# A change to a kernel

A Trainium2 kernel in raw Bass for eight cores. Each change is traced through the code before it is run; then its result is given, and at the end why.

## The inputs

From the reference program:

~~~python
kernel_name = 'mk_seq_postln_d1_jaxref_1024_5a8452'
~~~

The reference program's inputs, by name, type and shape, before any split over the cores:

~~~text
L0_attn_x: float32 [8, 4096, 1024]
L0_attn_Wq: float32 [1024, 1024]
L0_attn_Wk: float32 [1024, 1024]
L0_attn_Wv: float32 [1024, 2048]
L0_attn_Wg: float32 [1024, 2048]
L0_attn_gk_w1: float32 [1024, 16]
L0_attn_gk_w2: float32 [16, 1024]
L0_attn_gk_b2: float32 [1024]
L0_attn_g_norm_w: float32 [512]
L0_attn_Wo: float32 [2048, 1024]
L0_ffn_W_r: float32 [1024, 1024]
L0_ffn_W_k: float32 [1024, 1024]
L0_ffn_W_v: float32 [1024, 1024]
L0_ffn_mu_r: float32 [1024]
L0_ffn_mu_k: float32 [1024]
~~~

## The kernel

This version passes the check below. Parts that the changes do not touch are left out, as marked.

~~~python
import numpy as np
from contextlib import ExitStack
import concourse.bass as bass
import concourse.mybir as mybir
from concourse.bass_utils import run_bass_kernel_spmd
F32 = mybir.dt.float32
BF16 = mybir.dt.bfloat16
AF = mybir.ActivationFunctionType
ALU = mybir.AluOpType
L = 4096
D = 1024
T = 256
NT = L // T
EPS = 1e-5
LN16 = np.float32(np.log(16.0))
S116 = np.float32(1.0 / 16.0)
INV_D = float(1.0 / D)
def build_program():
    nc = bass.Bass("TRN2", target_bir_lowering=False)
    dt = nc.dram_tensor
    x_d = dt("x", [L, D], F32, kind="ExternalInput")
    xt_d = dt("xt", [NT, 128, 2048], F32, kind="ExternalInput")
    wv_d = dt("wv", [4, 128, 4096], F32, kind="ExternalInput")
    wg_d = dt("wg", [4, 128, 4096], F32, kind="ExternalInput")
# ... lines 25 to 44 left out
    with ExitStack() as ES:
        def sem(name):
            return ES.enter_context(nc.semaphore(name))
        def sems(name, n):
            return [sem(f"{name}{k}") for k in range(n)]
        ident = ES.enter_context(nc.sbuf_tensor("ident_s", [128, 128], BF16))
        gnw = ES.enter_context(nc.sbuf_tensor("gnw_s", [128, 4], F32))
        mur = ES.enter_context(nc.sbuf_tensor("mur_s", [128, 8], F32))
        muk = ES.enter_context(nc.sbuf_tensor("muk_s", [128, 8], F32))
        mhalf = ES.enter_context(nc.sbuf_tensor("mhalf", [128, 2], F32))
        with ExitStack() as P1:
            def sb(name, cols, dt_, rows=128):
                return P1.enter_context(nc.sbuf_tensor(name, [rows, cols], dt_))
            WV = sb("WV", 16384, BF16)
            WQ = sb("WQ", 8192, BF16)
            WK = sb("WK", 8192, BF16)
            WG = sb("WG", 16384, BF16)
            XT = [sb("XT0", 2048, BF16), sb("XT1", 2048, BF16)]
            F1 = sb("F1", 2048, F32)
            F2 = sb("F2", 2048, F32)
            SM = sb("SM", 2048, BF16)
            KS = sb("KS", 2048, BF16)
            S = sb("S", 4096, F32)
            V, SG = [None, None], [None, None]
            V[0], SG[0] = sb("V0", 4096, BF16), sb("SG0", 4096, BF16)
            QT = sb("QT", 2048, BF16)
            KT = sb("KT", 2048, BF16)
            PM = sb("PM", 1536, BF16)
            V[1], SG[1] = sb("V1", 4096, BF16), sb("SG1", 4096, BF16)
            SB = sb("SB", 4096, BF16)
            WS = sb("WS", 1024, F32)
            WSB = sb("WSB", 1024, BF16)
            SQJ = sb("SQJ", 1024, BF16)
# ... lines 78 to 82 left out
            EAC = [sb("EAC0", 8, F32), sb("EAC1", 8, F32), sb("EAC2", 8, F32)]
            ssq = sb("ssq", 8, F32)
            rln = sb("rln", 8, F32)
            rms = sb("rms", 8, F32)
        with ExitStack() as P2:
            def sb2(name, cols, dt_):
                return P2.enter_context(nc.sbuf_tensor(name, [128, cols], dt_))
            WO = sb2("WO", 16384, BF16)
# ... lines 91 to 93 left out
            OT = [sb2("OT0", 4096, BF16), sb2("OT1", 4096, BF16)]
            XB = [sb2("XB0", 2048, F32), sb2("XB1", 2048, F32)]
            U = [sb2("U0", 2048, F32), sb2("U1", 2048, F32), sb2("U2", 2048, F32)]
            SJ = sb2("SJ", 2048, BF16)
            ln1 = sb2("ln1", 16, F32)
            ln2 = sb2("ln2", 16, F32)
            YB = sb2("YB", 2048, BF16)
            YT = [sb2("YT0", 8 * 272, BF16), sb2("YT1", 8 * 272, BF16)]
            DY = sb2("DY", 2048, BF16)
            XR = sb2("XR", 2048, BF16)
            XK = sb2("XK", 2048, BF16)
            KA = sb2("KA", 2048, BF16)
            RK = sb2("RK", 1024, F32)
            SI = sb2("SI", 2048, F32)
            W = [sb2("W0", 2048, F32), sb2("W1", 2048, F32)]
        PX = [ES.enter_context(nc.psum_tensor(f"PX{k}", [128, 1024], F32)) for k in range(2)]
        PY = [ES.enter_context(nc.psum_tensor(f"PY{k}", [128, 1024], F32)) for k in range(2)]
        PR = [PY[0], PY[1], PX[0], PX[1]]
        s_cst, s_c2, s_gw = sem("s_cst"), sem("s_c2"), sem("s_gw")
        s_wv, s_wg, s_wq, s_wk = sems("s_wv", 4), sems("s_wg", 4), sems("s_wq", 2), sems("s_wk", 2)
        s_xt = sems("s_xt", 2)
        s_init = sem("s_init")
        s_wsl, s_wsm, s_wss, s_wcv = sem("s_wsl"), sem("s_wsm"), sem("s_wss"), sem("s_wcv")
        s_z1, s_z, s_vp, s_gp, s_qp, s_kp = sem("s_z1"), sem("s_z"), sem("s_vp"), sem("s_gp"), sem("s_qp"), sem("s_kp")
        s_a, s_o, s_kt, s_st = sem("s_a"), sem("s_o"), sem("s_kt"), sem("s_st")
        s_z1b, s_ez, s_ln, s_cum, s_em, s_eac, s_ep = (
            sem("s_z1b"), sem("s_ez"), sem("s_ln"), sem("s_cum"), sem("s_em"), sem("s_eac"), sem("s_ep"))
        s_va, s_vd, s_sg, s_qe, s_ke = sem("s_va"), sem("s_vd"), sem("s_sg"), sem("s_qe"), sem("s_ke")
        s_sta, s_mid = sem("s_sta"), sem("s_mid")
        s_pm, s_sq, s_rl, s_rr, s_og, s_ktc, s_su, s_sb = (
            sem("s_pm"), sem("s_sq"), sem("s_rl"), sem("s_rr"), sem("s_og"), sem("s_ktc"), sem("s_su"), sem("s_sb"))
        s_kst = sems("s_kst", 2)
# ... lines 126 to 134 left out
        def wait(E, s, v):
            if v > 0:
                E.wait_ge(s, v)
        YSLOT = {}
        for j in range(NT + 1):
            if j == 0:
                names = ["gk", "Z0", "Z1"]
            elif j == 1:
                names = ["gk", "Z0", "Z1", "kt0", "kt1", "st0", "st1", "st2", "st3", "A0", "A1", "o0", "o1", "o2", "o3"]
            elif j < NT:
                names = ["gk", "A0", "A1", "o0", "o1", "st0", "st1", "o2", "st2", "st3", "o3"]
            else:
                names = ["A0", "A1", "o0", "o1", "o2", "o3"]
            for nm in names:
                YSLOT[(j, nm)] = len(YSLOT) % 2
        def py(j, nm):
            return PY[YSLOT[(j, nm)]]
        def tensor_program(E):
            def tok_major(ps, w, xt, tb, half):
                for ng in range(2):
                    blk = half * 2 + ng
                    for kc in range(8):
                        mm = E.matmul(ps[:, ng * 512:(ng + 1) * 512],
                                      xt[:, kc * 256 + tb * 128:kc * 256 + tb * 128 + 128],
                                      w[:, blk * 4096 + kc * 512:blk * 4096 + kc * 512 + 512],
                                      start=(kc == 0), stop=(kc == 7))
                return mm
            def block_major(ps, w, xt, blk):
                for tb in range(2):
                    for kc in range(8):
                        mm = E.matmul(ps[:, tb * 512:(tb + 1) * 512],
                                      xt[:, kc * 256 + tb * 128:kc * 256 + tb * 128 + 128],
                                      w[:, blk * 4096 + kc * 512:blk * 4096 + kc * 512 + 512],
                                      start=(kc == 0), stop=(kc == 7))
                return mm
            def key_major(ps, w, sw, xt, half, first):
                if first:
                    E.wait_ge(sw[half], 16)
                for m4 in range(4):
                    for kc in range(8):
                        mm = E.matmul(ps[:, m4 * 256:(m4 + 1) * 256],
                                      w[:, half * 4096 + kc * 512 + m4 * 128:half * 4096 + kc * 512 + m4 * 128 + 128],
                                      xt[:, kc * 256:(kc + 1) * 256], start=(kc == 0), stop=(kc == 7))
                return mm
            def scores(j, s, hp):
                ps = py(j, f"A{hp}")
                whole = s in (0, NT - 1)
                E.wait_ge(s_qe, 2 * s + hp + 1)
                E.wait_ge(s_ke, 2 * s + hp + 1)
                for h2 in range(2):
                    for kc2 in range(2):
                        c = (hp * 4 + h2 * 2 + kc2) * 256
                        n = 256 if whole else 128
                        E.matmul(ps[:, h2 * 512 + 128:h2 * 512 + 128 + n], KT[:, c:c + 128], QT[:, c:c + n],
                                 start=(kc2 == 0), stop=(kc2 == 1))
                    for kc2 in range(2):
                        c = (hp * 4 + h2 * 2 + kc2) * 256
                        mm = E.matmul(ps[:, h2 * 512:h2 * 512 + 128], KT[:, c + 128:c + 256],
                                      QT[:, c + 128:c + 256], start=False, stop=(kc2 == 1),
                                      skip_group_check=True)
                mm.then_inc(s_a, 1)
            def chunk_out(j, s, h):
                ps = py(j, f"o{h}")
                E.wait_ge(s_pm, 2 * s + h // 2 + 1)
                if s > 0:
                    E.wait_ge(s_sb, 4 * (s - 1) + h + 1)
                v = V[s % 2]
                for tb in range(2):
                    if s > 0:
                        for kc2 in range(2):
                            c = 2 * h + kc2
                            E.matmul(ps[:, tb * 512:(tb + 1) * 512], QT[:, c * 256 + tb * 128:c * 256 + tb * 128 + 128],
                                     SB[:, c * 512:(c + 1) * 512], start=(kc2 == 0), stop=False)
                    for sk in range(tb + 1):
                        bi = (1, 2, 0)[tb + sk]
                        mm = E.matmul(ps[:, tb * 512:(tb + 1) * 512],
                                      PM[:, h * 384 + bi * 128:h * 384 + (bi + 1) * 128],
                                      v[:, sk * 2048 + h * 512:sk * 2048 + (h + 1) * 512],
                                      start=(s == 0 and sk == 0), stop=(sk == tb))
                mm.then_inc(s_o, 1)
            def half_out(j, s, u):
# ... lines 216 to 223 left out
                for h2 in range(2):
# ... lines 225 to 230 left out
                    mm = E.matmul(ps[:, h2 * 512:(h2 + 1) * 512],
                                  PM[:, h * 384 + (1 - tb) * 128:h * 384 + (1 - tb) * 128 + 128],
                                  v[:, tb * 2048 + h * 512:tb * 2048 + (h + 1) * 512], start=False, stop=True)
                mm.then_inc(s_o, 1)
            def key_transposes(hp):
                ps = py(1, f"kt{hp}")
                E.wait_ge(s_ke, hp + 1)
                for c4 in range(4):
                    for sk in range(2):
                        c = (hp * 4 + c4) * 256 + sk * 128
                        mm = E.matmul(ps[:, c4 * 256 + sk * 128:c4 * 256 + sk * 128 + 128], KT[:, c:c + 128],
                                      ident[:, :], start=True, stop=True)
                mm.then_inc(s_kt, 1)
            def first_state(h):
                ps = py(1, f"st{h}")
                E.wait_ge(s_ktc, h // 2 + 1)
                for kc2 in range(2):
                    for sk in range(2):
                        mm = E.matmul(ps[:, kc2 * 512:(kc2 + 1) * 512],
                                      KS[:, (2 * h + kc2) * 256 + sk * 128:(2 * h + kc2) * 256 + sk * 128 + 128],
                                      V[0][:, sk * 2048 + h * 512:sk * 2048 + (h + 1) * 512],
                                      start=(sk == 0), stop=(sk == 1))
                mm.then_inc(s_st, 1)
# ... lines 254 to 265 left out
            def low_rank(j):
                xt = XT[j % 2]
                E.wait_ge(s_xt[j % 2], 16 * (j // 2 + 1))
                for kc in range(8):
                    g = 32 * (kc % 4)
                    mm = E.matmul(py(j, "gk")[g:g + 32, 0:256], gw1[:, kc * 32:(kc + 1) * 32],
                                  xt[:, kc * 256:(kc + 1) * 256], start=(kc < 4), stop=(kc >= 4))
                mm.then_inc(s_z1, 1)
            def gate_logits(ps, half):
                for m4 in range(4):
                    m = half * 4 + m4
                    mm = E.matmul(ps[:, m4 * 256:(m4 + 1) * 256], gw2[:, m * 128:(m + 1) * 128],
                                  z1b[:, :], start=True, stop=True)
                mm.then_inc(s_z, 1)
            def v_unit(j, n):
                return tok_major(PX[n % 2], WV, XT[j % 2], n % 2, n // 2).then_inc(s_vp, 1)
            def g_unit(j, n):
                return tok_major(PX[n % 2], WG, XT[j % 2], n % 2, n // 2).then_inc(s_gp, 1)
            def q_unit(j, half):
                key_major(PX[half], WQ, s_wq, XT[j % 2], half, j == 0).then_inc(s_qp, 1)
            def k_unit(j, half):
                key_major(PX[half], WK, s_wk, XT[j % 2], half, j == 0).then_inc(s_kp, 1)
            def v_block(t, b):
                if b > 0:
                    E.wait_ge((s_vd, s_va)[t], b)
                block_major(PX[t], WV, XT[t], b).then_inc(s_vp, 1)
            def g_block(t, b):
                block_major(PX[t], WG, XT[t], b).then_inc(s_gp, 1)
            E.wait_ge(s_xt[0], 16)
            E.wait_ge(s_wv[0], 16)
            v_block(0, 0)
            E.wait_ge(s_xt[1], 16)
            v_block(1, 0)
            E.wait_ge(s_gw, 32)
            E.wait_ge(s_init, 2)
            low_rank(0)
            E.wait_ge(s_wv[1], 16)
            v_block(0, 1)
            E.wait_ge(s_z1b, 1)
            gate_logits(py(0, "Z0"), 0)
            gate_logits(py(0, "Z1"), 1)
            v_block(1, 1)
            E.wait_ge(s_wv[2], 16)
            v_block(0, 2)
            v_block(1, 2)
            E.wait_ge(s_wv[3], 16)
            v_block(0, 3)
            v_block(1, 3)
            for b in range(4):
                E.wait_ge(s_wg[b], 16)
                if b == 0:
                    E.wait_ge(s_vd, 4)
                else:
                    E.wait_ge(s_sg, 2 * b - 1)
                g_block(0, b)
                if b == 0:
                    E.wait_ge(s_va, 4)
                else:
                    E.wait_ge(s_sg, 2 * b)
                g_block(1, b)
            E.wait_ge(s_sg, 7)
            k_unit(0, 0)
            E.wait_ge(s_sg, 8)
            k_unit(0, 1)
            E.wait_ge(s_ez, 1)
            low_rank(1)
            E.wait_ge(s_z1b, 2)
            E.wait_ge(s_ez, 2)
            gate_logits(py(1, "Z0"), 0)
            gate_logits(py(1, "Z1"), 1)
            E.wait_ge(s_cst, 32)
            E.wait_ge(s_ez, 3)
            key_transposes(0)
            E.wait_ge(s_ez, 4)
            key_transposes(1)
            E.wait_ge(s_ke, 1)
            q_unit(0, 0)
            first_state(0)
            E.wait_ge(s_ktc, 2)
            first_state(1)
            E.wait_ge(s_ke, 2)
            q_unit(0, 1)
            E.wait_ge(s_su, 2)
            first_state(2)
            E.wait_ge(s_su, 4)
            first_state(3)
            E.wait_ge(s_qe, 1)
            k_unit(1, 0)
            E.wait_ge(s_su, 6)
            scores(1, 0, 0)
            E.wait_ge(s_su, 8)
            scores(1, 0, 1)
            E.wait_ge(s_qe, 2)
            k_unit(1, 1)
            chunk_out(1, 0, 0)
            E.wait_ge(s_pm, 2)
            chunk_out(1, 0, 1)
            E.wait_ge(s_ke, 3)
            q_unit(1, 0)
            E.wait_ge(s_og, 2)
            chunk_out(1, 0, 2)
            E.wait_ge(s_og, 4)
            chunk_out(1, 0, 3)
            E.wait_ge(s_ke, 4)
            q_unit(1, 1)
            for j in range(2, NT):
                s = j - 1
                if j == 2:
                    E.wait_ge(s_og, 6)
                else:
                    E.wait_ge(s_su, 8 * s)
                low_rank(j)
                E.wait_ge(s_og, 8 * s)
                scores(j, s, 0)
                if j == 2:
                    E.wait_ge(s_qe, 3)
                else:
                    E.wait_ge(s_ke, 2 * j - 1)
                v_unit(j, 0)
                E.wait_ge(s_z1b, j + 1)
                if j == 2:
                    E.wait_ge(s_qe, 4)
                else:
                    E.wait_ge(s_ke, 2 * j)
                gate_logits(PX[1], 0)
                scores(j, s, 1)
# ... lines 392 to 530 left out
        def scalar_program(E):
# ... lines 532 to 535 left out
            def v_block_copy(b):
                E.wait_ge(s_vp, 2 * b + 2)
                E.copy(V[1][:, :].rearrange("p (a c) -> p a c", a=2)[:, :, b * 512:(b + 1) * 512],
                       PX[1][:, :].rearrange("p (a c) -> p a c", a=2)).then_inc(s_va, 1)
            def norm(j, s, h):
                ps = py(j, f"o{h}")
                E.wait_ge(s_o, 4 * s + h + 1)
                for tb in range(2):
                    wait(E, s_sq, 8 * s + 2 * h + tb - 1)
                    E.activation(SQJ[:, tb * 512:(tb + 1) * 512], ps[:, tb * 512:(tb + 1) * 512], AF.Square,
                                 accum_out=ssq[:, 2 * h + tb:2 * h + tb + 1]).then_inc(s_sq, 1)
                E.wait_ge(s_sq, 8 * s + 2 * h + 2)
                E.activation(rln[:, 2 * h:2 * h + 2], ssq[:, 2 * h:2 * h + 2], AF.Ln,
                             scale=np.float32(1.0 / 512.0), bias=np.float32(EPS)).then_inc(s_rl, 1)
                E.wait_ge(s_rl, 4 * s + h + 1)
                E.activation(rms[:, 2 * h:2 * h + 2], rln[:, 2 * h:2 * h + 2], AF.Exp,
                             scale=np.float32(-0.5)).then_inc(s_rr, 1)
            def k_copy(hp):
                E.wait_ge(s_kt, hp + 1)
                E.copy(KS[:, hp * 1024:(hp + 1) * 1024], py(1, f"kt{hp}")[:, :]).then_inc(s_ktc, 1)
            def low_rank_copy(j):
                E.wait_ge(s_z1, j + 1)
                wait(E, s_z, 2 * j)
                E.activation(z1b[:, :], py(j, "gk")[:, 0:256], AF.Identity, bias=zb[:, 0:1]).then_inc(s_z1b, 1)
            def logits_exp(j, ps, half):
                wait(E, s_ke, 2 * j)
                E.wait_ge(s_z, 2 * j + half + 1)
                E.activation(F1[:, half * 1024:(half + 1) * 1024], ps[:, :], AF.Exp,
                             scale=np.float32(-1.0)).then_inc(s_ez, 1)
            def logits_ln(j):
                E.wait_ge(s_ez, 2 * j + 2)
                E.activation(F1[:, :], F1[:, :], AF.Ln, bias=np.float32(1.0)).then_inc(s_ln, 1)
            def decay_q(j):
                E.wait_ge(s_cum, j + 1)
                wait(E, s_qe, 2 * j)
                E.activation(F2[:, :], F1[:, :], AF.Exp, scale=-S116, bias=-LN16).then_inc(s_em, 1)
            def decay_k(j):
                wait(E, s_su, 8 * (j - 1))
                E.activation(EAC[j % 3][:, :], F1[:, 255::256], AF.Exp, scale=-S116).then_inc(s_eac, 1)
                E.wait_ge(s_eac, j + 1)
                E.wait_ge(s_em, j + 1)
                E.activation(F1[:, :], F1[:, :], AF.Exp, scale=S116).then_inc(s_ep, 1)
            def gate(j, n):
                E.wait_ge(s_gp, 4 * j + n + 1)
                if n == 0:
                    for u in range(4):
                        E.wait_ge(s_os[j % 2][u], 16 * (j // 2))
                E.activation(SG[j % 2][:, (n % 2) * 2048 + (n // 2) * 1024:(n % 2) * 2048 + (n // 2) * 1024 + 1024],
                             PX[n % 2][:, :], AF.Silu).then_inc(s_sg, 1)
            def gate_block(t, b):
                E.wait_ge(s_gp, 2 * b + t + 1)
                E.activation(SG[t][:, :].rearrange("p (a c) -> p a c", a=2)[:, :, b * 512:(b + 1) * 512],
                             PX[t][:, :].rearrange("p (a c) -> p a c", a=2), AF.Silu).then_inc(s_sg, 1)
            def first_state(h):
                E.wait_ge(s_st, h + 1)
                ps = py(1, f"st{h}")
                for kc2 in range(2):
                    c = 2 * h + kc2
                    ins = E.activation(SB[:, c * 512:(c + 1) * 512], ps[:, kc2 * 512:(kc2 + 1) * 512], AF.Identity,
                                       scale=EAC[0][:, c:c + 1])
                ins.then_inc(s_sb, 1)
                E.copy(S[:, h * 1024:(h + 1) * 1024], ps[:, :]).then_inc(s_su, 2)
            E.wait_ge(s_init, 3)
            v_block_copy(0)
            low_rank_copy(0)
            logits_exp(0, py(0, "Z0"), 0)
            logits_exp(0, py(0, "Z1"), 1)
            logits_ln(0)
            v_block_copy(1)
            v_block_copy(2)
            decay_q(0)
            decay_k(0)
            v_block_copy(3)
            for b in range(4):
                gate_block(0, b)
                gate_block(1, b)
            low_rank_copy(1)
            logits_exp(1, py(1, "Z0"), 0)
            logits_exp(1, py(1, "Z1"), 1)
            k_copy(0)
            k_copy(1)
            logits_ln(1)
            for h in range(4):
                first_state(h)
            decay_q(1)
            decay_k(1)
            for h in range(4):
                norm(1, 0, h)
            for j in range(2, NT):
                s = j - 1
                low_rank_copy(j)
# ... lines 627 to 689 left out
        def vector_program(E):
# ... lines 691 to 701 left out
            def v_block_copy(b):
                E.wait_ge(s_vp, 2 * b + 1)
                E.tensor_copy(V[0][:, :].rearrange("p (a c) -> p a c", a=2)[:, :, b * 512:(b + 1) * 512],
                              PX[0][:, :].rearrange("p (a c) -> p a c", a=2)).then_inc(s_vd, 1)
            def masked(j, s, hp):
                E.wait_ge(s_a, 2 * s + hp + 1)
                n = 384 if s in (0, NT - 1) else 256
                E.tensor_tensor(PM[:, hp * 768:(hp + 1) * 768].rearrange("p (a b) -> p a b", a=2)[:, :, 0:n],
                                py(j, f"A{hp}")[:, :].rearrange("p (a b) -> p a b", a=2)[:, :, 0:n],
                                mask3[:, 0:n].unsqueeze(1).broadcast_to([128, 2, n]),
                                ALU.mult).then_inc(s_pm, 1)
            def gated(j, s, h):
                ps = py(j, f"o{h}")
                E.wait_ge(s_rr, 4 * s + h + 1)
                for tb in range(2):
                    g = SG[s % 2][:, tb * 2048 + h * 512:tb * 2048 + (h + 1) * 512]
                    E.scalar_tensor_tensor(g, ps[:, tb * 512:(tb + 1) * 512], rms[:, 2 * h + tb:2 * h + tb + 1], g,
                                           ALU.mult, ALU.mult).then_inc(s_og, 1)
            def half_gated(j, s, u):
# ... lines 721 to 723 left out
                for h2 in range(2):
                    h = 2 * hp + h2
                    g = SG[s % 2][:, tb * 2048 + h * 512:tb * 2048 + (h + 1) * 512]
                    E.scalar_tensor_tensor(g, ps[:, h2 * 512:(h2 + 1) * 512], rms[:, 2 * u + h2:2 * u + h2 + 1], g,
                                           ALU.mult, ALU.mult).then_inc(s_og, 1)
            def sums(j):
                E.wait_ge(s_ln, j + 1)
                for kc in range(8):
                    ins = E.tensor_tensor_scan(F1[:, kc * 256:(kc + 1) * 256], F1[:, kc * 256:(kc + 1) * 256],
                                               F1[:, kc * 256:(kc + 1) * 256], 0.0, ALU.add, ALU.bypass)
                ins.then_inc(s_cum, 1)
            def mid_state(j, s, h):
                E.wait_ge(s_sta, 4 * (s - 1) + h + 1)
                E.wait_ge(s_o, 4 * s + (0 if h < 2 else 3))
                for kc2 in range(2):
                    c = 2 * h + kc2
                    ins = E.scalar_tensor_tensor(SM[:, (c % 4) * 512:(c % 4 + 1) * 512], S[:, c * 512:(c + 1) * 512],
                                                 EAC[(s - 1) % 3][:, c:c + 1],
                                                 py(j, f"st{h}")[:, kc2 * 512:(kc2 + 1) * 512], ALU.mult, ALU.add)
                ins.then_inc(s_mid, 1)
# ... lines 744 to 759 left out
            def queries(j, half):
                sl = slice(half * 1024, (half + 1) * 1024)
                E.wait_ge(s_em, j + 1)
                E.wait_ge(s_qp, 2 * j + half + 1)
                wait(E, s_o, 4 * (j - 2) + 3 + half if j > 2 else 0)
                E.tensor_tensor(QT[:, sl], PX[half][:, :], F2[:, sl], ALU.mult).then_inc(s_qe, 1)
            def keys(j):
                E.wait_ge(s_ep, j + 1)
                for half in range(2):
                    sl = slice(half * 1024, (half + 1) * 1024)
                    E.wait_ge(s_kp, 2 * j + half + 1)
                    if j == 1:
                        E.wait_ge(s_a, half + 1)
                        E.wait_ge(s_kt, half + 1)
                    elif j > 1:
                        E.wait_ge(s_kst[half], 16 * (j - 1))
                    E.tensor_tensor(KT[:, sl], PX[half][:, :], F1[:, sl], ALU.mult).then_inc(s_ke, 1)
            v_block_copy(0)
            v_block_copy(1)
            sums(0)
            v_block_copy(2)
            v_block_copy(3)
            keys(0)
            queries(0, 0)
            sums(1)
            queries(0, 1)
            E.wait_ge(s_cst, 32)
            masked(1, 0, 0)
            masked(1, 0, 1)
            keys(1)
            gated(1, 0, 0)
            gated(1, 0, 1)
            queries(1, 0)
            gated(1, 0, 2)
            gated(1, 0, 3)
            queries(1, 1)
            E.wait_ge(s_su, 8)
            for j in range(2, NT):
                s = j - 1
                masked(j, s, 0)
# ... lines 800 to 913 left out
        def gpsimd_program(E):
            def load_xt(j):
                E.dma_start(out=XT[j % 2][:, :], in_=xt_d[j, :, :]).then_inc(s_xt[j % 2], 16)
            def load_v(b):
                E.dma_start(out=WV[:, b * 4096:(b + 1) * 4096], in_=wv_d[b, :, :]).then_inc(s_wv[b], 16)
            load_xt(0)
            load_v(0)
            load_xt(1)
            E.dma_start(out=gw1[:, :], in_=gw1_d[:, :]).then_inc(s_gw, 16)
            E.dma_start(out=gw2[:, :], in_=gw2_d[:, :]).then_inc(s_gw, 16)
            load_v(1)
            load_v(2)
            load_v(3)
            for b in range(4):
                E.dma_start(out=WG[:, b * 4096:(b + 1) * 4096], in_=wg_d[b, :, :]).then_inc(s_wg[b], 16)
            for b in range(2):
                E.dma_start(out=WK[:, b * 4096:(b + 1) * 4096], in_=wk_d[b, :, :]).then_inc(s_wk[b], 16)
            E.dma_start(out=mask3[:, :], in_=mask_d[:, :]).then_inc(s_cst, 16)
            E.dma_start(out=ident[:, :], in_=ident_d[:, :]).then_inc(s_cst, 16)
            for b in range(2):
                E.dma_start(out=WQ[:, b * 4096:(b + 1) * 4096], in_=wq_d[b, :, :]).then_inc(s_wq[b], 16)
            E.wait_ge(s_qp, 2)
            load_xt(2)
            E.wait_ge(s_c2, 64)
            for j in range(NT):
                if 1 < j < NT - 1:
                    E.wait_ge(s_kp, 2 * j)
                    E.wait_ge(s_qp, 2 * j)
                    load_xt(j + 1)
                E.wait_ge(s_wsl, 16 * (j + 1))
                wait(E, s_wss, 16 * j)
# ... lines 945 to 974 left out
        def sync_program(E):
# ... lines 976 to 987 left out
                E.dma_start(out=o_d[s * T + tb * 128:s * T + tb * 128 + 128, hp * 1024:(hp + 1) * 1024],
                            in_=SG[s % 2][:, tb * 2048 + hp * 1024:tb * 2048 + (hp + 1) * 1024]
                            ).then_inc(s_os[s % 2][u], 16)
            E.wait_ge(s_wq[1], 16)
            for j in range(NT):
                wait(E, s_wsm, j)
                E.dma_start(out=WS[:, :], in_=wo_d[j, :, :]).then_inc(s_wsl, 16)
                if j > 1:
# ... lines 996 to 1067 left out
    def blocks(w, nb):
        n = w.shape[1] // nb
        return np.ascontiguousarray(w.reshape(8, 128, nb, n).transpose(2, 1, 0, 3).reshape(nb, 128, 8 * n))
# ... lines 1071 to 1105 left out
~~~

## The check

Each version is built for the chip and then run in the instruction-level simulator with its race detector on. The run must end, and the outputs must be finite and agree with the reference within bounds. A version can fail by a data race, a semaphore race, a deadlock, NaN or inf, wrong values, a read of memory that it has not written, or a refusal by the build. The simulator fills memory that was never written with NaN and refuses most reads of bytes that still belong to an earlier tile.

## Change 1, to the kernel above

~~~diff
--- before.py
+++ after.py
@@ -106,12 +106,18 @@
             RK = sb2("RK", 1024, F32)
             SI = sb2("SI", 2048, F32)
             W = [sb2("W0", 2048, F32), sb2("W1", 2048, F32)]
+        KT0, QT0 = SM, SB
+        FK = [F1, S[:, 0:2048], F1]
+        FQ = [F2, S[:, 2048:4096], F2]
+        def decays(F, j):
+            return F[j] if j < 2 else F[2]
         PX = [ES.enter_context(nc.psum_tensor(f"PX{k}", [128, 1024], F32)) for k in range(2)]
         PY = [ES.enter_context(nc.psum_tensor(f"PY{k}", [128, 1024], F32)) for k in range(2)]
         PR = [PY[0], PY[1], PX[0], PX[1]]
         s_cst, s_c2, s_gw = sem("s_cst"), sem("s_c2"), sem("s_gw")
         s_wv, s_wg, s_wq, s_wk = sems("s_wv", 4), sems("s_wg", 4), sems("s_wq", 2), sems("s_wk", 2)
         s_xt = sems("s_xt", 2)
+        s_wva, s_wvb = sems("s_wva", 4), sems("s_wvb", 2)
         s_init = sem("s_init")
         s_wsl, s_wsm, s_wss, s_wcv = sem("s_wsl"), sem("s_wsm"), sem("s_wss"), sem("s_wcv")
         s_z1, s_z, s_vp, s_gp, s_qp, s_kp = sem("s_z1"), sem("s_z"), sem("s_vp"), sem("s_gp"), sem("s_qp"), sem("s_kp")
@@ -140,7 +146,7 @@
             if j == 0:
                 names = ["gk", "Z0", "Z1"]
             elif j == 1:
-                names = ["gk", "Z0", "Z1", "kt0", "kt1", "st0", "st1", "st2", "st3", "A0", "A1", "o0", "o1", "o2", "o3"]
+                names = ["gk", "Z0", "Z1", "kt0", "kt1", "A0", "A1", "st0", "o0", "st1", "o1", "st2", "o2", "st3", "o3"]
             elif j < NT:
                 names = ["gk", "A0", "A1", "o0", "o1", "st0", "st1", "o2", "st2", "st3", "o3"]
             else:
@@ -149,6 +155,7 @@
                 YSLOT[(j, nm)] = len(YSLOT) % 2
         def py(j, nm):
             return PY[YSLOT[(j, nm)]]
+        GORDER = [(0, 0), (1, 0), (0, 1), (1, 1), (0, 2), (0, 3), (1, 2), (1, 3)]
         def tensor_program(E):
             def tok_major(ps, w, xt, tb, half):
                 for ng in range(2):
@@ -159,9 +166,9 @@
                                       w[:, blk * 4096 + kc * 512:blk * 4096 + kc * 512 + 512],
                                       start=(kc == 0), stop=(kc == 7))
                 return mm
-            def block_major(ps, w, xt, blk):
-                for tb in range(2):
-                    for kc in range(8):
+            def block_major(ps, w, xt, blk, kcs=range(8)):
+                for tb in range(2):
+                    for kc in kcs:
                         mm = E.matmul(ps[:, tb * 512:(tb + 1) * 512],
                                       xt[:, kc * 256 + tb * 128:kc * 256 + tb * 128 + 128],
                                       w[:, blk * 4096 + kc * 512:blk * 4096 + kc * 512 + 512],
@@ -179,18 +186,19 @@
             def scores(j, s, hp):
                 ps = py(j, f"A{hp}")
                 whole = s in (0, NT - 1)
-                E.wait_ge(s_qe, 2 * s + hp + 1)
-                E.wait_ge(s_ke, 2 * s + hp + 1)
+                kt, qt = (KT0, QT0) if s == 0 else (KT, QT)
+                E.wait_ge(s_qe, 2 * s + hp + 1 if s > 1 else 1 + 2 * hp if s == 0 else 2 + 2 * hp)
+                E.wait_ge(s_ke, 2 * s + hp + 1 if s > 1 else 1 + 2 * hp if s == 0 else 2 + 2 * hp)
                 for h2 in range(2):
                     for kc2 in range(2):
                         c = (hp * 4 + h2 * 2 + kc2) * 256
                         n = 256 if whole else 128
-                        E.matmul(ps[:, h2 * 512 + 128:h2 * 512 + 128 + n], KT[:, c:c + 128], QT[:, c:c + n],
+                        E.matmul(ps[:, h2 * 512 + 128:h2 * 512 + 128 + n], kt[:, c:c + 128], qt[:, c:c + n],
                                  start=(kc2 == 0), stop=(kc2 == 1))
                     for kc2 in range(2):
                         c = (hp * 4 + h2 * 2 + kc2) * 256
-                        mm = E.matmul(ps[:, h2 * 512:h2 * 512 + 128], KT[:, c + 128:c + 256],
-                                      QT[:, c + 128:c + 256], start=False, stop=(kc2 == 1),
+                        mm = E.matmul(ps[:, h2 * 512:h2 * 512 + 128], kt[:, c + 128:c + 256],
+                                      qt[:, c + 128:c + 256], start=False, stop=(kc2 == 1),
                                       skip_group_check=True)
                 mm.then_inc(s_a, 1)
             def chunk_out(j, s, h):
@@ -234,11 +242,11 @@
                 mm.then_inc(s_o, 1)
             def key_transposes(hp):
                 ps = py(1, f"kt{hp}")
-                E.wait_ge(s_ke, hp + 1)
+                E.wait_ge(s_ke, 2 * hp + 1)
                 for c4 in range(4):
                     for sk in range(2):
                         c = (hp * 4 + c4) * 256 + sk * 128
-                        mm = E.matmul(ps[:, c4 * 256 + sk * 128:c4 * 256 + sk * 128 + 128], KT[:, c:c + 128],
+                        mm = E.matmul(ps[:, c4 * 256 + sk * 128:c4 * 256 + sk * 128 + 128], KT0[:, c:c + 128],
                                       ident[:, :], start=True, stop=True)
                 mm.then_inc(s_kt, 1)
             def first_state(h):
@@ -282,109 +290,119 @@
             def g_unit(j, n):
                 return tok_major(PX[n % 2], WG, XT[j % 2], n % 2, n // 2).then_inc(s_gp, 1)
             def q_unit(j, half):
-                key_major(PX[half], WQ, s_wq, XT[j % 2], half, j == 0).then_inc(s_qp, 1)
+                key_major(PX[half if j > 1 else j], WQ, s_wq, XT[j % 2], half, j == 0).then_inc(s_qp, 1)
             def k_unit(j, half):
-                key_major(PX[half], WK, s_wk, XT[j % 2], half, j == 0).then_inc(s_kp, 1)
-            def v_block(t, b):
+                key_major(PX[half if j > 1 else j], WK, s_wk, XT[j % 2], half, j == 0).then_inc(s_kp, 1)
+            def v_block(t, b, kcs=range(8)):
                 if b > 0:
                     E.wait_ge((s_vd, s_va)[t], b)
-                block_major(PX[t], WV, XT[t], b).then_inc(s_vp, 1)
-            def g_block(t, b):
-                block_major(PX[t], WG, XT[t], b).then_inc(s_gp, 1)
+                return block_major(PX[t], WV, XT[t], b, kcs)
+            def g_block(n):
+                t, b = GORDER[n]
+                if t == 0:
+                    E.wait_ge(s_wg[b], 16)
+                if n < 2:
+                    E.wait_ge(s_qe, 3 + n)
+                else:
+                    E.wait_ge(s_sg, n - 1)
+                block_major(PX[n % 2], WG, XT[t], b).then_inc(s_gp, 1)
             E.wait_ge(s_xt[0], 16)
-            E.wait_ge(s_wv[0], 16)
-            v_block(0, 0)
+            for part in range(4):
+                E.wait_ge(s_wva[part], 16)
+                mm = v_block(0, 0, (2 * part, 2 * part + 1))
+            mm.then_inc(s_vp, 1)
             E.wait_ge(s_xt[1], 16)
-            v_block(1, 0)
+            v_block(1, 0).then_inc(s_vp, 1)
             E.wait_ge(s_gw, 32)
             E.wait_ge(s_init, 2)
             low_rank(0)
-            E.wait_ge(s_wv[1], 16)
-            v_block(0, 1)
+            E.wait_ge(s_wvb[0], 16)
+            v_block(0, 1, range(4))
             E.wait_ge(s_z1b, 1)
             gate_logits(py(0, "Z0"), 0)
             gate_logits(py(0, "Z1"), 1)
-            v_block(1, 1)
-            E.wait_ge(s_wv[2], 16)
-            v_block(0, 2)
-            v_block(1, 2)
-            E.wait_ge(s_wv[3], 16)
-            v_block(0, 3)
-            v_block(1, 3)
-            for b in range(4):
-                E.wait_ge(s_wg[b], 16)
-                if b == 0:
-                    E.wait_ge(s_vd, 4)
-                else:
-                    E.wait_ge(s_sg, 2 * b - 1)
-                g_block(0, b)
-                if b == 0:
-                    E.wait_ge(s_va, 4)
-                else:
-                    E.wait_ge(s_sg, 2 * b)
-                g_block(1, b)
-            E.wait_ge(s_sg, 7)
-            k_unit(0, 0)
-            E.wait_ge(s_sg, 8)
-            k_unit(0, 1)
+            E.wait_ge(s_wvb[1], 16)
+            v_block(0, 1, range(4, 8)).then_inc(s_vp, 1)
+            v_block(1, 1).then_inc(s_vp, 1)
             E.wait_ge(s_ez, 1)
             low_rank(1)
+            E.wait_ge(s_wv[2], 16)
+            v_block(0, 2).then_inc(s_vp, 1)
             E.wait_ge(s_z1b, 2)
             E.wait_ge(s_ez, 2)
             gate_logits(py(1, "Z0"), 0)
             gate_logits(py(1, "Z1"), 1)
+            v_block(1, 2).then_inc(s_vp, 1)
+            E.wait_ge(s_wv[3], 16)
+            v_block(0, 3).then_inc(s_vp, 1)
+            v_block(1, 3).then_inc(s_vp, 1)
+            E.wait_ge(s_vd, 4)
+            k_unit(0, 0)
+            E.wait_ge(s_va, 4)
+            k_unit(1, 0)
             E.wait_ge(s_cst, 32)
             E.wait_ge(s_ez, 3)
             key_transposes(0)
+            E.wait_ge(s_ke, 1)
+            k_unit(0, 1)
+            E.wait_ge(s_ke, 2)
+            k_unit(1, 1)
             E.wait_ge(s_ez, 4)
             key_transposes(1)
-            E.wait_ge(s_ke, 1)
             q_unit(0, 0)
+            E.wait_ge(s_ke, 4)
+            q_unit(1, 0)
+            E.wait_ge(s_ktc, 1)
+            scores(1, 0, 0)
+            E.wait_ge(s_qe, 1)
+            q_unit(0, 1)
+            E.wait_ge(s_qe, 2)
+            q_unit(1, 1)
+            E.wait_ge(s_ktc, 2)
+            scores(1, 0, 1)
+            g_block(0)
+            E.wait_ge(s_pm, 1)
             first_state(0)
-            E.wait_ge(s_ktc, 2)
+            g_block(1)
+            E.wait_ge(s_pm, 2)
+            chunk_out(1, 0, 0)
+            E.wait_ge(s_su, 2)
+            E.wait_ge(s_sb, 1)
             first_state(1)
-            E.wait_ge(s_ke, 2)
-            q_unit(0, 1)
-            E.wait_ge(s_su, 2)
+            g_block(2)
+            E.wait_ge(s_og, 2)
+            chunk_out(1, 0, 1)
+            E.wait_ge(s_su, 4)
+            E.wait_ge(s_sb, 2)
             first_state(2)
-            E.wait_ge(s_su, 4)
+            g_block(3)
+            g_block(4)
+            E.wait_ge(s_og, 4)
+            chunk_out(1, 0, 2)
+            E.wait_ge(s_su, 6)
+            E.wait_ge(s_sb, 3)
             first_state(3)
-            E.wait_ge(s_qe, 1)
-            k_unit(1, 0)
-            E.wait_ge(s_su, 6)
-            scores(1, 0, 0)
-            E.wait_ge(s_su, 8)
-            scores(1, 0, 1)
-            E.wait_ge(s_qe, 2)
-            k_unit(1, 1)
-            chunk_out(1, 0, 0)
-            E.wait_ge(s_pm, 2)
-            chunk_out(1, 0, 1)
-            E.wait_ge(s_ke, 3)
-            q_unit(1, 0)
-            E.wait_ge(s_og, 2)
-            chunk_out(1, 0, 2)
-            E.wait_ge(s_og, 4)
+            g_block(5)
+            E.wait_ge(s_og, 6)
             chunk_out(1, 0, 3)
-            E.wait_ge(s_ke, 4)
-            q_unit(1, 1)
+            g_block(6)
+            g_block(7)
             for j in range(2, NT):
                 s = j - 1
+                E.wait_ge(s_su, 8 * s)
                 if j == 2:
-                    E.wait_ge(s_og, 6)
-                else:
-                    E.wait_ge(s_su, 8 * s)
+                    E.wait_ge(s_sb, 4)
                 low_rank(j)
                 E.wait_ge(s_og, 8 * s)
                 scores(j, s, 0)
                 if j == 2:
-                    E.wait_ge(s_qe, 3)
+                    E.wait_ge(s_sg, 7)
                 else:
                     E.wait_ge(s_ke, 2 * j - 1)
                 v_unit(j, 0)
                 E.wait_ge(s_z1b, j + 1)
                 if j == 2:
-                    E.wait_ge(s_qe, 4)
+                    E.wait_ge(s_sg, 8)
                 else:
                     E.wait_ge(s_ke, 2 * j)
                 gate_logits(PX[1], 0)
@@ -537,13 +555,15 @@
                 E.wait_ge(s_vp, 2 * b + 2)
                 E.copy(V[1][:, :].rearrange("p (a c) -> p a c", a=2)[:, :, b * 512:(b + 1) * 512],
                        PX[1][:, :].rearrange("p (a c) -> p a c", a=2)).then_inc(s_va, 1)
-            def norm(j, s, h):
+            def squares(j, s, h):
                 ps = py(j, f"o{h}")
                 E.wait_ge(s_o, 4 * s + h + 1)
                 for tb in range(2):
                     wait(E, s_sq, 8 * s + 2 * h + tb - 1)
                     E.activation(SQJ[:, tb * 512:(tb + 1) * 512], ps[:, tb * 512:(tb + 1) * 512], AF.Square,
                                  accum_out=ssq[:, 2 * h + tb:2 * h + tb + 1]).then_inc(s_sq, 1)
+            def norm(j, s, h):
+                squares(j, s, h)
                 E.wait_ge(s_sq, 8 * s + 2 * h + 2)
                 E.activation(rln[:, 2 * h:2 * h + 2], ssq[:, 2 * h:2 * h + 2], AF.Ln,
                              scale=np.float32(1.0 / 512.0), bias=np.float32(EPS)).then_inc(s_rl, 1)
@@ -558,23 +578,29 @@
                 wait(E, s_z, 2 * j)
                 E.activation(z1b[:, :], py(j, "gk")[:, 0:256], AF.Identity, bias=zb[:, 0:1]).then_inc(s_z1b, 1)
             def logits_exp(j, ps, half):
-                wait(E, s_ke, 2 * j)
+                f = decays(FK, j)
+                if j > 1:
+                    E.wait_ge(s_ke, 2 * j)
                 E.wait_ge(s_z, 2 * j + half + 1)
-                E.activation(F1[:, half * 1024:(half + 1) * 1024], ps[:, :], AF.Exp,
+                E.activation(f[:, half * 1024:(half + 1) * 1024], ps[:, :], AF.Exp,
                              scale=np.float32(-1.0)).then_inc(s_ez, 1)
             def logits_ln(j):
+                f = decays(FK, j)
                 E.wait_ge(s_ez, 2 * j + 2)
-                E.activation(F1[:, :], F1[:, :], AF.Ln, bias=np.float32(1.0)).then_inc(s_ln, 1)
+                E.activation(f[:, 0:2048], f[:, 0:2048], AF.Ln, bias=np.float32(1.0)).then_inc(s_ln, 1)
             def decay_q(j):
                 E.wait_ge(s_cum, j + 1)
-                wait(E, s_qe, 2 * j)
-                E.activation(F2[:, :], F1[:, :], AF.Exp, scale=-S116, bias=-LN16).then_inc(s_em, 1)
+                if j > 1:
+                    E.wait_ge(s_qe, 2 * j)
+                E.activation(decays(FQ, j)[:, 0:2048], decays(FK, j)[:, 0:2048], AF.Exp,
+                             scale=-S116, bias=-LN16).then_inc(s_em, 1)
             def decay_k(j):
+                f = decays(FK, j)
                 wait(E, s_su, 8 * (j - 1))
-                E.activation(EAC[j % 3][:, :], F1[:, 255::256], AF.Exp, scale=-S116).then_inc(s_eac, 1)
+                E.activation(EAC[j % 3][:, :], f[:, 255:2048:256], AF.Exp, scale=-S116).then_inc(s_eac, 1)
                 E.wait_ge(s_eac, j + 1)
                 E.wait_ge(s_em, j + 1)
-                E.activation(F1[:, :], F1[:, :], AF.Exp, scale=S116).then_inc(s_ep, 1)
+                E.activation(f[:, 0:2048], f[:, 0:2048], AF.Exp, scale=S116).then_inc(s_ep, 1)
             def gate(j, n):
                 E.wait_ge(s_gp, 4 * j + n + 1)
                 if n == 0:
@@ -582,10 +608,11 @@
                         E.wait_ge(s_os[j % 2][u], 16 * (j // 2))
                 E.activation(SG[j % 2][:, (n % 2) * 2048 + (n // 2) * 1024:(n % 2) * 2048 + (n // 2) * 1024 + 1024],
                              PX[n % 2][:, :], AF.Silu).then_inc(s_sg, 1)
-            def gate_block(t, b):
-                E.wait_ge(s_gp, 2 * b + t + 1)
+            def gate_block(n):
+                t, b = GORDER[n]
+                E.wait_ge(s_gp, n + 1)
                 E.activation(SG[t][:, :].rearrange("p (a c) -> p a c", a=2)[:, :, b * 512:(b + 1) * 512],
-                             PX[t][:, :].rearrange("p (a c) -> p a c", a=2), AF.Silu).then_inc(s_sg, 1)
+                             PX[n % 2][:, :].rearrange("p (a c) -> p a c", a=2), AF.Silu).then_inc(s_sg, 1)
             def first_state(h):
                 E.wait_ge(s_st, h + 1)
                 ps = py(1, f"st{h}")
@@ -594,7 +621,6 @@
                     ins = E.activation(SB[:, c * 512:(c + 1) * 512], ps[:, kc2 * 512:(kc2 + 1) * 512], AF.Identity,
                                        scale=EAC[0][:, c:c + 1])
                 ins.then_inc(s_sb, 1)
-                E.copy(S[:, h * 1024:(h + 1) * 1024], ps[:, :]).then_inc(s_su, 2)
             E.wait_ge(s_init, 3)
             v_block_copy(0)
             low_rank_copy(0)
@@ -602,25 +628,34 @@
             logits_exp(0, py(0, "Z1"), 1)
             logits_ln(0)
             v_block_copy(1)
+            low_rank_copy(1)
+            logits_exp(1, py(1, "Z0"), 0)
+            logits_exp(1, py(1, "Z1"), 1)
             v_block_copy(2)
+            logits_ln(1)
             decay_q(0)
             decay_k(0)
             v_block_copy(3)
-            for b in range(4):
-                gate_block(0, b)
-                gate_block(1, b)
-            low_rank_copy(1)
-            logits_exp(1, py(1, "Z0"), 0)
-            logits_exp(1, py(1, "Z1"), 1)
+            decay_q(1)
+            decay_k(1)
             k_copy(0)
             k_copy(1)
-            logits_ln(1)
-            for h in range(4):
-                first_state(h)
-            decay_q(1)
-            decay_k(1)
-            for h in range(4):
-                norm(1, 0, h)
+            gate_block(0)
+            first_state(0)
+            gate_block(1)
+            squares(1, 0, 0)
+            first_state(1)
+            gate_block(2)
+            squares(1, 0, 1)
+            first_state(2)
+            gate_block(3)
+            gate_block(4)
+            squares(1, 0, 2)
+            first_state(3)
+            gate_block(5)
+            squares(1, 0, 3)
+            gate_block(6)
+            gate_block(7)
             for j in range(2, NT):
                 s = j - 1
                 low_rank_copy(j)
@@ -713,6 +748,8 @@
             def gated(j, s, h):
                 ps = py(j, f"o{h}")
                 E.wait_ge(s_rr, 4 * s + h + 1)
+                if s == 0:
+                    E.wait_ge(s_sg, (1, 3, 5, 6)[h])
                 for tb in range(2):
                     g = SG[s % 2][:, tb * 2048 + h * 512:tb * 2048 + (h + 1) * 512]
                     E.scalar_tensor_tensor(g, ps[:, tb * 512:(tb + 1) * 512], rms[:, 2 * h + tb:2 * h + tb + 1], g,
@@ -727,11 +764,19 @@
                     E.scalar_tensor_tensor(g, ps[:, h2 * 512:(h2 + 1) * 512], rms[:, 2 * u + h2:2 * u + h2 + 1], g,
                                            ALU.mult, ALU.mult).then_inc(s_og, 1)
             def sums(j):
+                f = decays(FK, j)
                 E.wait_ge(s_ln, j + 1)
                 for kc in range(8):
-                    ins = E.tensor_tensor_scan(F1[:, kc * 256:(kc + 1) * 256], F1[:, kc * 256:(kc + 1) * 256],
-                                               F1[:, kc * 256:(kc + 1) * 256], 0.0, ALU.add, ALU.bypass)
+                    ins = E.tensor_tensor_scan(f[:, kc * 256:(kc + 1) * 256], f[:, kc * 256:(kc + 1) * 256],
+                                               f[:, kc * 256:(kc + 1) * 256], 0.0, ALU.add, ALU.bypass)
                 ins.then_inc(s_cum, 1)
+            def first_rms(h):
+                E.wait_ge(s_sq, 2 * h + 2)
+                E.tensor_scalar(rln[:, 2 * h:2 * h + 2], ssq[:, 2 * h:2 * h + 2], 1.0 / 512.0, EPS,
+                                ALU.mult, ALU.add).then_inc(s_rl, 1)
+            def first_state(h):
+                E.wait_ge(s_sb, h + 1)
+                E.tensor_copy(S[:, h * 1024:(h + 1) * 1024], py(1, f"st{h}")[:, :]).then_inc(s_su, 2)
             def mid_state(j, s, h):
                 E.wait_ge(s_sta, 4 * (s - 1) + h + 1)
                 E.wait_ge(s_o, 4 * s + (0 if h < 2 else 3))
@@ -760,40 +805,48 @@
             def queries(j, half):
                 sl = slice(half * 1024, (half + 1) * 1024)
                 E.wait_ge(s_em, j + 1)
-                E.wait_ge(s_qp, 2 * j + half + 1)
+                E.wait_ge(s_qp, 2 * j + half + 1 if j > 1 else 2 * half + j + 1)
                 wait(E, s_o, 4 * (j - 2) + 3 + half if j > 2 else 0)
-                E.tensor_tensor(QT[:, sl], PX[half][:, :], F2[:, sl], ALU.mult).then_inc(s_qe, 1)
+                E.tensor_tensor((QT if j > 0 else QT0)[:, sl], PX[half if j > 1 else j][:, :],
+                                decays(FQ, j)[:, sl], ALU.mult).then_inc(s_qe, 1)
+            def first_keys(j, half):
+                sl = slice(half * 1024, (half + 1) * 1024)
+                E.wait_ge(s_ep, j + 1)
+                E.wait_ge(s_kp, 2 * half + j + 1)
+                E.tensor_tensor((KT0, KT)[j][:, sl], PX[j][:, :], decays(FK, j)[:, sl], ALU.mult).then_inc(s_ke, 1)
             def keys(j):
                 E.wait_ge(s_ep, j + 1)
                 for half in range(2):
                     sl = slice(half * 1024, (half + 1) * 1024)
                     E.wait_ge(s_kp, 2 * j + half + 1)
-                    if j == 1:
-                        E.wait_ge(s_a, half + 1)
-                        E.wait_ge(s_kt, half + 1)
-                    elif j > 1:
-                        E.wait_ge(s_kst[half], 16 * (j - 1))
+                    E.wait_ge(s_kst[half], 16 * (j - 1))
                     E.tensor_tensor(KT[:, sl], PX[half][:, :], F1[:, sl], ALU.mult).then_inc(s_ke, 1)
             v_block_copy(0)
             v_block_copy(1)
             sums(0)
             v_block_copy(2)
+            sums(1)
             v_block_copy(3)
-            keys(0)
-            queries(0, 0)
-            sums(1)
-            queries(0, 1)
+            for half in range(2):
+                first_keys(0, half)
+                first_keys(1, half)
             E.wait_ge(s_cst, 32)
-            masked(1, 0, 0)
-            masked(1, 0, 1)
-            keys(1)
+            for half in range(2):
+                queries(0, half)
+                queries(1, half)
+                masked(1, 0, half)
+            first_state(0)
+            first_rms(0)
+            first_state(1)
             gated(1, 0, 0)
+            first_rms(1)
+            first_state(2)
             gated(1, 0, 1)
-            queries(1, 0)
+            first_rms(2)
+            first_state(3)
             gated(1, 0, 2)
+            first_rms(3)
             gated(1, 0, 3)
-            queries(1, 1)
-            E.wait_ge(s_su, 8)
             for j in range(2, NT):
                 s = j - 1
                 masked(j, s, 0)
@@ -917,28 +970,39 @@
             def load_v(b):
                 E.dma_start(out=WV[:, b * 4096:(b + 1) * 4096], in_=wv_d[b, :, :]).then_inc(s_wv[b], 16)
             load_xt(0)
-            load_v(0)
+            for part in range(4):
+                E.dma_start(out=WV[:, part * 1024:(part + 1) * 1024],
+                            in_=wv_d[0, :, part * 1024:(part + 1) * 1024]).then_inc(s_wva[part], 16)
             load_xt(1)
             E.dma_start(out=gw1[:, :], in_=gw1_d[:, :]).then_inc(s_gw, 16)
             E.dma_start(out=gw2[:, :], in_=gw2_d[:, :]).then_inc(s_gw, 16)
-            load_v(1)
+            for part in range(2):
+                E.dma_start(out=WV[:, 4096 + part * 2048:4096 + (part + 1) * 2048],
+                            in_=wv_d[1, :, part * 2048:(part + 1) * 2048]).then_inc(s_wvb[part], 16)
             load_v(2)
             load_v(3)
-            for b in range(4):
-                E.dma_start(out=WG[:, b * 4096:(b + 1) * 4096], in_=wg_d[b, :, :]).then_inc(s_wg[b], 16)
             for b in range(2):
                 E.dma_start(out=WK[:, b * 4096:(b + 1) * 4096], in_=wk_d[b, :, :]).then_inc(s_wk[b], 16)
             E.dma_start(out=mask3[:, :], in_=mask_d[:, :]).then_inc(s_cst, 16)
             E.dma_start(out=ident[:, :], in_=ident_d[:, :]).then_inc(s_cst, 16)
             for b in range(2):
                 E.dma_start(out=WQ[:, b * 4096:(b + 1) * 4096], in_=wq_d[b, :, :]).then_inc(s_wq[b], 16)
-            E.wait_ge(s_qp, 2)
+            for b in range(4):
+                E.dma_start(out=WG[:, b * 4096:(b + 1) * 4096], in_=wg_d[b, :, :]).then_inc(s_wg[b], 16)
+            def first_power(h):
+                E.wait_ge(s_rl, h + 1)
+                E.tensor_tensor(rms[:, 2 * h:2 * h + 2], rln[:, 2 * h:2 * h + 2], mhalf[:, :], ALU.pow).then_inc(s_rr, 1)
+            E.wait_ge(s_init, 3)
+            for h in range(3):
+                first_power(h)
+            E.wait_ge(s_gp, 6)
             load_xt(2)
+            first_power(3)
             E.wait_ge(s_c2, 64)
             for j in range(NT):
                 if 1 < j < NT - 1:
                     E.wait_ge(s_kp, 2 * j)
-                    E.wait_ge(s_qp, 2 * j)
+                    E.wait_ge(s_gp, 4 * j)
                     load_xt(j + 1)
                 E.wait_ge(s_wsl, 16 * (j + 1))
                 wait(E, s_wss, 16 * j)
@@ -988,7 +1052,7 @@
                 E.dma_start(out=o_d[s * T + tb * 128:s * T + tb * 128 + 128, hp * 1024:(hp + 1) * 1024],
                             in_=SG[s % 2][:, tb * 2048 + hp * 1024:tb * 2048 + (hp + 1) * 1024]
                             ).then_inc(s_os[s % 2][u], 16)
-            E.wait_ge(s_wq[1], 16)
+            E.wait_ge(s_wg[3], 16)
             for j in range(NT):
                 wait(E, s_wsm, j)
                 E.dma_start(out=WS[:, :], in_=wo_d[j, :, :]).then_inc(s_wsl, 16)
~~~

### Trace

1. The hunks, in order.
 - Aliases: KT0=SM and QT0=SB. FK/FQ for j=1 are the halves of S.
 - New semaphores s_wva (4) and s_wvb (2). The PY name order for j=1 changes, and GORDER is new.
 - Tensor: partial kcs in block_major; new waits in scores; key_transposes reads KT0; q/k units use PX[j] for j<2; prologue rewritten; entry to j=2 changed.
 - Scalar: squares split from norm; decay buffers chosen by j; gate_block by n; the S copy removed; order changed.
 - Vector: s_sg wait in gated; first_rms, first_state (S copy) and first_keys added; kst wait kept.
 - GpSimd: split WV loads, WG after WQ, first_power, new load_xt waits. Sync: s_wg[3] replaces s_wq[1].

2. Split WV loads. Part p covers columns p*1024 to (p+1)*1024, which are kc=2p and 2p+1 at 512 each. Block 1 part 0 covers kc 0 to 3 at 4096. The PE waits s_wva[part] before each pair and s_wvb before each half. Start is only at kc=0, and each tb owns one 2 KiB bank of PX0, so the gate logits in between (in PY) cannot clear its bits. s_vp counts v00=1, v10=2, v01=3, v11=4, v02=5, v12=6, v03=7, v13=8, which match `2 * b + 1` and `2 * b + 2`.

3. PY slots. j=0: gk 0, Z0 1, Z1 0. j=1: gk 1, Z0 0, Z1 1, kt0 0, kt1 1, A0 0, A1 1, every st 0, every o 1. j=2: gk 0, A0 1. Reuse:
 - low_rank(1) in PY1 after s_ez 1; Z0 of j=1 in PY0 after s_ez 2; Z1 in PY1 after s_z1b 2.
 - kt0 after s_ez 3, kt1 after s_ez 4, A0 after s_ktc 1, A1 after s_ktc 2.
 - st0 after s_pm 1, o0 after s_pm 2.
 - st(h+1) after both s_su and s_sb, so the ACT and Vector readers are both done. Vector's copy waits s_sb, so those two never meet in the bank.
 - o(h+1) after s_og 2(h+1), which follows s_rr, s_rl and s_sq.
 - low_rank(2) after s_su 8 and s_sb 4; scores(2,1,0) in PY1 after s_og 8.
Each bank is released.

4. PX slots. k_unit(0,0) follows s_vd 4, k_unit(1,0) s_va 4, k_unit(0,1) s_ke 1, k_unit(1,1) s_ke 2. q_unit(0,0) prints no wait of its own; does it overwrite unread keys(0,1) data? key_transposes(1) just before waits `2 * hp + 1` = 3, which is that read. q_unit(1,0) waits s_ke 4; the later ones s_qe 1 and 2; g_block(0) and (1) s_qe 3 and 4; g_block(n) waits s_sg n-1, the gate of n-2. v_unit(2,0) waits s_sg 7 and gate_logits s_sg 8: gates 6 and 7, the last users.

5. Interleaved counts. Keys and queries run (0,0),(1,0),(0,1),(1,1). Scores at s=0 wait 1 and 3, at s=1 wait 2 and 4, at s=2 wait 5 and 6. s_kp and s_qp follow `2 * half + j + 1`. All name the right producer.

6. Aliases. SB columns 0:2048 hold QT0. ACT first_state(0) writes SB 0:1024 and first_state(1) 1024:2048, after s_st. The PE issues both scores before first_state(0), and the Trainium skill's TensorE page states that matmuls start and complete in program order, so s_st follows the last QT0 read. SM (KT0) is rewritten by mid_state only after s_sta and s_o 4 or more. S columns 0:2048 and 2048:4096 are last read by keys(1,1) and queries(1,1) on Vector; Vector's S copies wait s_sb, which follows s_st, and the PE waited s_ke 4 before st0 and s_qe 4 before st1. ACT's reads of S end before s_em and s_ep, which Vector waited on. Every S byte read at j=1 was first written by logits_exp(1) or decay_q(1).

7. `f[:, 255:2048:256]` gives 255 to 2047, eight columns for EAC. z1b is rewritten only after s_z 2. At j=2, F1 needs s_ke 4 and F2 s_qe 4, both reachable.

8. Deadlock walk. ACT: vcopy1, low_rank_copy(1), exp(1), vcopy2, ln(1), decays(0), vcopy3, decays(1). The PE reaches v12 after the logits of j=1 with s_va 2 from vcopy1; v13 needs s_va 3, from vcopy2. Vector sums(1) needs ln(1), which follows vcopy2, which needs v12; nothing there needs v03. Later loop for h=0: st0, S copy, o0, squares(0), first_rms(0), first_power(0); Vector then does first_state(1), which needs st1, whose PE wait is s_su 2 and s_sb 1, and then gated(0). The PE asks s_og 2 only after st1 and g_block(2); g_block(2) needs s_sg 1. Middle, h=2: o2 needs s_og 4; gated(1) needs s_sg 3 (gate 2), issued before squares(1); first_state(2) of Vector needs st2, issued earlier on the PE. Last: gated(3) needs s_sg 6 (gate 5), before squares(3). GpSimd's s_gp 6 is g_block(5), ahead of o3. No cycle.

9. Gate data in `gated`: SG[0] block h is n=0,2,4,5, hence s_sg 1,3,5,6, as coded. SG[1] blocks end with gate 7, ahead of any s=1 squares on ACT's strict FIFO.

10. XT reloads. load_xt(2) overwrites XT[0]; its last reader is n=5, s_gp 6. load_xt(3) waits s_gp 8, the last XT[1] read. For j>2, s_qp was replaced by s_gp. Could q_unit(j-1) be unfinished? The printed `E.wait_ge(s_ke, 2 * j - 1)` before v_unit(j,0) makes k the last PX user of a chunk, and s_kp 2j is still waited, so q precedes it in the PE queue.

11. The KS refill is unseen. Previously keys(1) waited s_a, which followed first states; that implied order is gone. Can the DMA for s=1 overwrite KS while first_state reads it? Sync at j=2 waits s_wsm 2. If that is raised in GpSimd's loop, it follows first_power(3), so s_rl 4, squares(3), and ACT's first_state(3), after s_st 4. The deciding lines are not printed; the visible chain favours safety.

12. first_power: rln from Vector by s_rl, rms to Vector by s_rr, all in SBUF, [128,2] shapes. mhalf's writer is unseen; s_init 3 is waited, the same level ACT starts on. s_rl passing from Vector to the later ACT norm is ordered through s_og 8 and s_o.

13. Weighing: printed banks, counts and aliases all close. The riskiest new access is S reused as decay scratch and SB as QT0; the PE order before s_st, the PE's earlier waits on s_ke and s_qe, and Vector's wait on s_sb close it. What remains is the unseen KS refill and the mhalf initialisation. The forecast is that the version passes.

Verdict before the run: it passes the check (chance of passing: 80 in 100).

### Result

The version passed the check. It also gave the right result on a Trainium2 chip.

## Why change 1 passed

A near version failed with a data race:

~~~text
PsumBankConflict: PSUM bank conflict (core 0): DVE READ(PY0) and the earlier Activation READ(PY0) both use PSUM bank 4, partitions 0-31, and nothing orders them: the earlier instruction is Activation instruction #22 and engine DVE is only synchronized with Activation instructions through #20.
Prior Instruction I-11678 : ACT Activation out=[dt.bfloat16@SB_set:[[4096, 128], [1, 512]]] in=[dt.float32@PY0_set:[[1024, 128], [1, 512]], 0, dt.float32@EAC0_set:[[8, 128], [1, 1]], 0] func=ActivationFunctionType.Identity 
Current Instruction I-9301 : DVE TensorCopy out=[dt.float32@S_set:[[4096, 128], [1, 1024]]] in=[dt.float32@PY0_set:[[1024, 128], [1, 1024]]]  update:S[s_su]+=2
~~~

From that version to this one:

~~~diff
--- before.py
+++ after.py
@@ -776,5 +776,5 @@
                                 ALU.mult, ALU.add).then_inc(s_rl, 1)
             def first_state(h):
-                E.wait_ge(s_st, h + 1)
+                E.wait_ge(s_sb, h + 1)
                 E.tensor_copy(S[:, h * 1024:(h + 1) * 1024], py(1, f"st{h}")[:, :]).then_inc(s_su, 2)
             def mid_state(j, s, h):
~~~

The place where the near version broke is the bank pair holding `st{h}`. The change moves the S copy from ScalarE to the Vector engine, so two engines now read the same PY0 tile. Before, `E.copy(S[:, h * 1024:(h + 1) * 1024], ps[:, :])` followed the two activations in ScalarE's own queue.

In the new Vector `first_state`, `E.wait_ge(s_sb, h + 1)` keeps it right. ScalarE raises `s_sb` with `ins.then_inc(s_sb, 1)` on the second activation of each h, and ScalarE is strict FIFO, so both of its reads are over before the copy starts. The PE waits for `s_su` and `s_sb` before the next state.

The near version waited `s_st` there. That count shows only that the PE has written; it frees ScalarE and Vector together. The message names that pair: ScalarE's Identity activation on PY0, scaled from EAC0, and Vector's TensorCopy of 1024 columns into S, both in bank 4.

The rule comes from the message and from the Trainium skill's PSUM page: two engines may not touch one bank and quadrant at once, read against read included. By that page the near version could collide on a chip too, if the two reads overlap in time; that was not run.

The trace in hindsight. Step 3 decided it: "Vector's copy waits s_sb, so those two never meet in the bank". Recounted, st0 to st3 all sit in PY0, and st1 waits s_su 2 and s_sb 1.



Step 13 named the S and SB aliases as riskiest; the near version shows the shared PY0 read was one line from failing, though step 3 had closed it. Step 11 rested on a guess about where `s_wsm` is raised, step 12 on the unseen writer of `mhalf`, and step 10 in part on left-out PE lines. The pass settles these for the simulator, and the chip run gave the right result.

To carry over. When a PSUM read moves to another engine, check that it is ordered against the first engine's reads of that bank and quadrant, as the wait on `s_sb` does here, and not only behind the matmul that filled it.
